# A change to a kernel

A Trainium2 kernel in raw Bass. Each change is traced through the code before it is run; then its result is given, and at the end why.

## The inputs

The reference program's inputs, by name, type and shape:

~~~text
x: float32 [3125, 128]
src: int32 [53125]
dst: int32 [53125]
L0_gnn_W: float32 [128, 128]
L0_gnn_b: float32 [128]
L0_gnn_gamma: float32 [128]
L0_gnn_beta: float32 [128]
L1_gnn_gcn_w: float32 [128, 128]
L1_gnn_gcn_b: float32 [128]
L1_gnn_gat_w: float32 [128, 256]
L1_gnn_att_src: float32 [2, 128]
L1_gnn_att_dst: float32 [2, 128]
L1_gnn_gat_b: float32 [128]
L1_gnn_ln_gamma: float32 [128]
L1_gnn_ln_beta: float32 [128]
L2_gnn_W: float32 [5, 256, 256]
L2_gnn_w_ih: float32 [768, 256]
L2_gnn_w_hh: float32 [768, 256]
L2_gnn_b_ih: float32 [768]
L2_gnn_b_hh: float32 [768]
L2_gnn_l0_w: float32 [256, 384]
L2_gnn_l0_b: float32 [256]
L2_gnn_l1_w: float32 [128, 256]
L2_gnn_l1_b: float32 [128]
L3_gnn_W_map: float32 [128, 128]
L3_gnn_b_map: float32 [128]
L3_gnn_W1: float32 [128, 64]
L3_gnn_att_src1: float32 [8, 8]
L3_gnn_att_dst1: float32 [8, 8]
L3_gnn_b1: float32 [64]
L3_gnn_W2: float32 [64, 128]
L3_gnn_att_src2: float32 [1, 128]
L3_gnn_att_dst2: float32 [1, 128]
L3_gnn_b2: float32 [128]
~~~

## The kernel

This version passes the check below. Parts that the changes do not touch are left out, as marked.

~~~python
from contextlib import ExitStack
import numpy as np
import concourse.bass as bass
from concourse import mybir
F32 = mybir.dt.float32
BF16 = mybir.dt.bfloat16
I32 = mybir.dt.int32
F16 = mybir.dt.float16
ALU = mybir.AluOpType
ACT = mybir.ActivationFunctionType
AX = mybir.AxisListType
P = 128
N = 3125
E = 53125
D = 128
NT = -(-N // P)
NP = NT * P
# ... lines 18 to 21 left out
ER = ET * P // EPR
ETR = EPR // P
REAL = ET + NT - 1
KJ = 8
KP = 59
STEPS = KP * KJ
HEADS = 8
ROWS = 64 + HEADS
# ... lines 30 to 32 left out
NEG = 0.2
EPS = 1e-5
S2 = 256
LAYERS = 5
W = 16
NW = 196
ND = NW * W
ROW = NT * W
# ... lines 41 to 45 left out
BP = BK * BJ
# ... lines 47 to 55 left out
GT = 3
NGC = 8
assert REAL % EG == 0 and REAL % 4 == 0 and ER * EPR == ET * P and REAL - KP < STEPS - KP < REAL
assert ND >= N and BP > BSTEPS and NMC * MC == ND and 2 * HALF == BP
class Chain:
    def __init__(self, nc, name):
        self.nc, self.name = nc, name
        self.done = nc.alloc_semaphore(name + "_done")
# ... lines 64 to 69 left out
    def together(self):
        return _Together(self)
# ... lines 72 to 75 left out
    def op(self, engine, build):
        self._queue(engine, build, 0)
# ... lines 78 to 102 left out
            def _(e):
                emit(e, queues["p"])
            @block.tensor
            def _(e):
                emit(e, queues["t"])
            @block.vector
            def _(e):
                emit(e, queues["v"])
            @block.scalar
            def _(e):
                emit(e, queues["a"])
            @block.sync
            def _(e):
                emit(e, queues["s"])
                for c in chains:
                    wait(e, c, c.counts, (0, 0, 0))
# ... lines 119 to 127 left out
def grid(ap, at, rows, width, pitch=EPR):
    return bass.AP(ap.tensor, ap.offset + at, [[pitch, rows], [1, width]])
def half_way(lo, hi):
    return lo + 4 * ((hi - lo + 4) // 8)
def over_nodes(ap, nt=NT):
    return ap.unsqueeze(1).to_broadcast([ap.shape[0], nt, ap.shape[1]])
def over_features(ap, w):
    return ap.unsqueeze(2).to_broadcast([ap.shape[0], ap.shape[1], w])
class EdgeTables:
    def __init__(self, k, st, ps):
        nc = k.nc
        self.k, self.ps = k, ps
        sb = lambda name, shape, dt=F32: k.sb("tables_" + name, shape, dt, st)
# ... lines 141 to 145 left out
        self.reached = sb("reached", [ER, ETR, STEPS], BF16)
# ... lines 147 to 158 left out
        (self.drawn, self.loaded, self.made, self.stored, self.counted, self.fetched, self.kept, self.turned, self.taken,
         self.placed, self.ended) = (
            nc.alloc_semaphore("tables_" + n) for n in (
                "drawn", "loaded", "made", "stored", "counted", "fetched", "kept", "turned", "taken", "placed", "ended"))
    def gpsimd(self, e):
        small = dict(allow_small_or_imprecise_dtypes=True)
# ... lines 165 to 191 left out
        k, ps, made = self.k, self.ps, self.made
# ... lines 193 to 256 left out
        k, ps = self.k, self.ps
# ... lines 258 to 267 left out
        at = slice(KP - 1, (KJ - 1) * KP, KP)
        e.scalar_tensor_tensor(k.last[:, at], k.valid[:, at], self.tail[:, 0:1], k.last[:, at], ALU.mult, ALU.max)
    def scalar_steps(self, e):
        k, ps = self.k, self.ps
# ... lines 272 to 276 left out
        ps = self.ps
# ... lines 278 to 285 left out
    def tensor_turn(self, e):
        ps, ident = self.ps, self.k.ident
# ... lines 288 to 296 left out
class Kernel:
# ... lines 298 to 300 left out
        self.count = 0
# ... lines 302 to 304 left out
    def sb(self, what, shape, dt=F32, stack=None, side=None):
        return (stack or self.stack).enter_context(self.nc.sbuf_tensor(self.name(what), shape, dt, side=side))
    def far(self, what, shape, dt=F32, stack=None):
        return self.sb(what, shape, dt, stack, "right")
    def dram(self, what, shape, dt=F32):
        return self.nc.dram_tensor(self.name(what), shape, dt, kind="Internal").ap()
    def psum(self, stack, shape=(P, 8, 512)):
        return stack.enter_context(self.nc.psum_tensor(self.name("psum"), list(shape), F32))
    def constants(self):
        sb = self.sb
        self.ident = sb("ident", [P, P])
        self.iota = sb("iota", [P, P])
        self.pidx = sb("pidx", [P, 1])
        self.ones = sb("ones", [P, P])
# ... lines 319 to 324 stand in the diff
        self.lanes = ((Chain(self.nc, "low"), 0, SPLIT), (Chain(self.nc, "high"), SPLIT, NT))
        with c.together():
            c.op("p", lambda e: e.memset(self.ident[:], 0.0))
# ... lines 328 to 334 left out
        with c.together():
            c.op("p", lambda e: e.affine_select(out=self.ident[:], in_=self.ident[:], compare_op=ALU.not_equal,
                                                fill=1.0, base=0, pattern=[[-1, P]], channel_multiplier=1))
# ... lines 338 to 344 stand in the diff
        self.fold_1, self.fold_b = far("fold_1", [P, ROWS + HEADS]), far("fold_b", [P, ROWS + HEADS])
        self.out_r, self.tab_r = far("edge_out_r", [1, STEPS], I32), far("edge_tab_r", [1, STEPS], I32)
        self.floor, self.minus = far("edge_floor", [P, STEPS]), far("edge_minus", [P, STEPS])
        self.src_idx = far("src_idx", [P, STEPS], I32)
        self.valid = far("valid", [P, STEPS])
        self.last = far("last", [P, STEPS])
# ... lines 351 to 354 left out
    def adjacency(self, h, own, parts, norms):
        nc = self.nc
        self.adj = self.dram("adj", [P, NW + SPARE, ROW], F16)
        st = ExitStack()
# ... lines 359 to 362 left out
        tile_i, before = self.sb("node_tile", [P, NT], I32, st), self.sb("node_before", [P, NT], F32, st)
        scale, shift = self.sb("scale", [P, NT], F32, st), self.sb("shift", [P, NT], F32, st)
        dst_rows = self.dram("dst_rows", [NS, SE])
        iota_hot, iota_low = self.sb("iota_hot", [P, ROW], F16, st), self.sb("iota_low", [P, P], F16, st)
        ps = self.psum(st)
# ... lines 368 to 380 left out
    def adjacency_tables(self, ps, keyt, lowt, keep_r, dest_r, seam_r, iota_hot, iota_low, nodes, norm, fold, first_w):
        nc = self.nc
        st = ExitStack()
        sb = lambda *a: self.sb(*a, stack=st)
# ... lines 385 to 392 left out
        reached = sb("reached", [ER, 2, BP], BF16)
# ... lines 394 to 402 left out
        (loaded, stored, fetched, counted, made, turned, taken) = (nc.alloc_semaphore("pairs_" + n) for n in (
            "loaded", "stored", "fetched", "counted", "made", "turned", "taken"))
        drawn, nodes_in = nc.alloc_semaphore("pairs_drawn"), nc.alloc_semaphore("nodes_in")
        node, node_tile, before, dst_rows = nodes
        scale, shift = norm
# ... lines 408 to 413 left out
        numbered, spread, compared, tiled, normed, rooted, listed = (nc.alloc_semaphore("nodes_" + n) for n in (
            "numbered", "spread", "compared", "tiled", "normed", "rooted", "listed"))
        flat = ps[:].rearrange("p b n -> p (b n)")
        with nc.Block() as block:
            @block.gpsimd
            def _(e):
                small = dict(allow_small_or_imprecise_dtypes=True)
                e.iota(tile_no[:], [[1, 2]], base=0, channel_multiplier=2, **small)
                e.iota(step_row[:], [[1, BP]], base=0, channel_multiplier=0, **small)
                e.iota(step_c[:], [[BK, BJ]], base=0, channel_multiplier=1, **small)
                e.iota(hot_f[:], [[P, NT], [WORD, W]], base=0, channel_multiplier=0, **small)
                e.iota(spare_r[:], [[0, -(-BP // SPARE)], [1, SPARE]], base=NW, channel_multiplier=0, **small).then_inc(drawn, 1)
                e.iota(node_row[:], [[1, NP]], base=0, channel_multiplier=0, **small)
                e.iota(node[:], [[P, NT]], base=0, channel_multiplier=1, **small).then_inc(numbered, 1)
                e.wait_ge(made, 7)
                e.wait_ge(stored, 16)
                for j in range(BJ):
                    e.indirect_dma_start(out=rows[:, j, :], out_offset=None, in_=table,
                                         in_offset=bass.IndirectOffsetOnAxis(ap=tile_i[:, j:j + 1], axis=0)
                                         ).then_inc(fetched, 16)
# ... lines 434 to 538 left out
            def _(e):
                e.wait_ge(made, 15)
                e.copy(low_f[:], low_i[:]).then_inc(taken, 1)
                e.wait_ge(turned, 1)
                e.copy(lowt[:], ps[:, 4:6, 0:BP])
                e.wait_ge(normed, 4)
                e.sqrt(scale[:], scale[:]).then_inc(rooted, 1)
# ... lines 546 to 573 left out
    def adjacency_counts(self, ps, keyt, lowt, keep_r, dest_r, seam_r, iota_hot, iota_low, nodes, norm, fold, h, first_w, own,
                         parts, norms):
        nc = self.nc
        st = ExitStack()
# ... lines 578 to 588 left out
        node, node_tile, before, dst_rows = nodes
        scale, shift = norm
        near = self.sb("node_near", [P, NT, SE], F32, st)
        less = self.sb("node_less", [P, DG, SE], BF16, st)
        until, after = self.sb("node_until", [P, NT], F32, st), self.sb("node_after", [P, NT], F32, st)
        step_on = self.sb("node_step_on", [P, 2, P], F32, st)
        brought, under, summed, ended, moved, degree = (nc.alloc_semaphore("degree_" + n) for n in (
# ... lines 596 to 601 left out
        hw_made, hw_taken, rooted, norm_kept, norm_in = (nc.alloc_semaphore("first_" + n) for n in (
            "made", "taken", "rooted", "norm_kept", "norm_in"))
        hw_at = {240 + 11 * n: n for n in range(14)}
        group = lambda n: range(n // 2 * 4, min(NT, n // 2 * 4 + 4))
        folds, kept = nc.alloc_semaphore("fold_made"), nc.alloc_semaphore("fold_kept")
# ... lines 607 to 610 left out
            def _(e):
                for t in range(NT):
                    e.indirect_dma_start(out=near[:, t, :], out_offset=None, in_=dst_rows,
                                         in_offset=bass.IndirectOffsetOnAxis(ap=node_tile[:, t:t + 1], axis=0)
                                         ).then_inc(brought, 16)
# ... lines 616 to 793 left out
        st = ExitStack()
        ps = self.psum(st)
        cols = self.sb("gcn_adj", [P, 2, MC // W, ROW], F16, st)
        sums = self.sb("gcn_sums", [P, NP], F32, st)
        ident_h = self.sb("gcn_ident", [P, P], F16, st)
        moments, mean = self.sb("gcn_moments", [P, NGC, 6], F32, st), self.sb("gcn_mean", [P, 2], F32, st)
        vec = self.sb("gcn_vec", [P, 3], F32, st)
        scale, shift = self.sb("gcn_scale", [P, 1], F32, st), self.sb("gcn_shift", [P, 1], F32, st)
        gamma, beta, bias = (vec[:, i:i + 1] for i in range(3))
        near, far, agg, taken, own_in, seen, normed, rooted, eased, turned, added, given, also = (
            nc.alloc_semaphore("first_" + n) for n in (
                "near", "far", "agg", "taken_sums", "own_in", "seen", "normed", "root", "eased", "turned", "added", "given", "also"))
        loaded = [nc.alloc_semaphore(f"first_loaded{s}") for s in range(2)]
# ... lines 807 to 812 left out
            def _(e):
                for c, (lo, hi) in enumerate(spans):
                    if c >= 2:
                        e.wait_ge(agg, c - 1)
                    e.dma_start(cols[:, c % 2, 0:(hi - lo) // W, :], self.adj[:, lo // W:hi // W, :]).then_inc(loaded[c % 2], 16)
                    if c == 1:
                        for i, n in enumerate(("gamma", "beta", "b")):
                            e.dma_start(vec[:, i:i + 1], self.ins["L0_gnn_" + n].rearrange("(p a) -> p a", a=1)).then_inc(given, 16)
                        n = load(e, also)
                e.wait_ge(also, 16 * n)
            @block.scalar
            def _(e):
                for n in range(NT // grp):
                    at = slice(n * grp, (n + 1) * grp)
                    e.wait_ge(far, n + 1)
                    e.copy(parts[:, at, 1, :], own[:, at, :]).then_inc(near, 1)
                e.wait_ge(normed, 2)
                e.sqrt(scale[:], scale[:]).then_inc(rooted, 1)
                e.wait_ge(normed, 6)
                for q, (t0, t1) in enumerate(pieces):
                    at = slice(t0 * P, min(t1 * P, ND))
                    e.activation(sums[:, at], sums[:, at], ACT.Relu, scale=scale[:, 0:1], bias=shift[:, 0:1]).then_inc(eased, 1)
            @block.vector
            def _(e):
                def add_own(c):
                    e.wait_ge(loaded[c % 2], 16 * (c // 2) + 16)
                    for i, (t, p) in enumerate(tiles[c]):
                        at = cols[:, c % 2, 8 * i:8 * i + p // W, t * W:(t + 1) * W]
                        inst = e.tensor_tensor(at, at, ident_h[:, 0:p].rearrange("p (w n) -> p w n", n=W), ALU.add)
                    inst.then_inc(own_in, 1)
# ... lines 843 to 919 left out
        st = ExitStack()
        bias, gamma, beta = rows
        ps = self.psum(st)
        cols = self.sb("gcn_adj", [P, 2, MC // W, ROW], F16, st)
        sums = self.sb("gcn_sums", [P, 2, MC], F32, st)
        ident_h = self.sb("gcn_ident", [P, P], F16, st)
        stats, both = self.sb("gcn_stats", [P, NT, 6], F32, st), self.sb("gcn_both", [P, NT, 2], F32, st)
        scale, shift = self.sb("gcn_scale", [P, NT], F32, st), self.sb("gcn_shift", [P, NT], F32, st)
        near, far, agg, summed, turned, own_in, begun, steps, rooted, eased, back, kept = (
            nc.alloc_semaphore("second_" + n) for n in (
                "near", "far", "agg", "summed", "turned", "own_in", "begun", "steps", "rooted", "eased", "back", "kept"))
        loaded = [nc.alloc_semaphore(f"second_loaded{s}") for s in range(2)]
# ... lines 932 to 935 left out
            def _(e):
                for c, (lo, hi) in enumerate(spans):
                    if c >= 2:
                        e.wait_ge(agg, c - 1)
                    e.dma_start(cols[:, c % 2, 0:(hi - lo) // W, :], self.adj[:, lo // W:hi // W, :]).then_inc(loaded[c % 2], 16)
# ... lines 941 to 973 left out
                def add_own(c):
                    e.wait_ge(loaded[c % 2], 16 * (c // 2) + 16)
                    for i, (t, p) in enumerate(tiles[c]):
                        at = cols[:, c % 2, 8 * i:8 * i + p // W, t * W:(t + 1) * W]
                        inst = e.tensor_tensor(at, at, ident_h[:, 0:p].rearrange("p (w n) -> p w n", n=W), ALU.add)
                    inst.then_inc(own_in, 1)
# ... lines 980 to 1065 left out
    def run_lanes(self, *others):
        (low, _, _), (high, _, _) = self.lanes
        low.run(high, *others)
    def to_features(self, ps, h, ht, width=D):
        flat = ps[:].rearrange("p b n -> p (b n)")
        for c, lo, hi in self.lanes:
# ... lines 1072 to 1082 left out
    def layer_norm(self, st, x, d, gamma=None, beta=None, taken=None):
        stats = taken if taken is not None else self.sb("stats", [P, NT, 6], F32, st)
        both = self.sb("mean_var", [P, NT, 2], F32, st)
        scale, shift = self.sb("scale", [P, NT], F32, st), self.sb("shift", [P, NT], F32, st)
        for c, lo, hi in self.lanes:
# ... lines 1088 to 1115 left out
    def row(self, name, st, parts=P):
# ... lines 1117 to 1141 left out
        st = ExitStack()
# ... lines 1143 to 1147 left out
        ps = self.psum(st)
        inner = ExitStack()
        h, first = self.sb("h3", [P, NT, D], F32, inner), self.sb("first3", [P, NP], F32, inner)
        flat = ps[:].rearrange("p b n -> p (b n)")
        self.layer_norm(inner, self.x[:], h[:])
        self.to_features(ps, h, first)
        for lane, lo, hi in self.lanes:
            at = slice(lo, hi)
            def product(e, lo=lo, hi=hi):
                for t in range(lo, hi):
                    last = e.matmul(flat[:, t * P:t * P + ROWS + HEADS], first[:, t * P:(t + 1) * P], self.fold_1[:],
                                    start=True, stop=True)
                return last
# ... lines 1161 to 1172 left out
        heads = hx[:, :, 0:64].rearrange("p t (h c) -> p t h c", h=HEADS)
        for lane, lo, hi in self.lanes:
# ... lines 1175 to 1181 left out
    def edge_chunks(self, ps, table, acc, ad, high, tab):
        nc = self.nc
        st = ExitStack()
        floor, minus, out_r, tab_r = self.floor, self.minus, self.out_r, self.tab_r
        begun = nc.alloc_semaphore("edge_begun")
# ... lines 1187 to 1208 left out
        flat = ps[:].rearrange("p b n -> p (b n)")
# ... lines 1210 to 1215 left out
        size = [min(KP, REAL - c * KP) for c in range(KJ)]
        steps = lambda c: slice(c * KP, c * KP + size[c])
        per_step = lambda t: t.unsqueeze(2).to_broadcast([P, t.shape[1], HEADS])
        per_node = lambda t: t.unsqueeze(2).to_broadcast([P, NT, HEADS])
        channels = lambda t: t.unsqueeze(3).to_broadcast([P, t.shape[1], HEADS, 8])
        by_head = lambda t: t.rearrange("p s (h c) -> p s h c", h=HEADS)
        with nc.Block() as block:
            @block.gpsimd
            def _(e):
                for c in range(KJ):
                    if c >= 2:
                        e.wait_ge(summed, c - 1)
                    for s in range(size[c]):
                        k = c * KP + s
                        e.indirect_dma_start(out=rows[:, c % 2, s, 0:ROWS], out_offset=None, in_=table,
                                             in_offset=bass.IndirectOffsetOnAxis(ap=self.src_idx[:, k:k + 1], axis=0)
                                             ).then_inc(fetched[c % 2], 16)
            @block.sync
            def _(e):
                for g in range(groups):
                    if g >= 2:
                        e.wait_ge(hots_t, g - 1)
                    of = self.row_scratch[g * EG * P:(g + 1) * EG * P]
                    e.dma_start(place[:, g % 2, :], of.partition_broadcast(P)).then_inc(placed[g % 2], 16)
# ... lines 1240 to 1388 left out
            def _(e):
# ... lines 1390 to 1394 left out
                for c in range(KJ):
# ... lines 1396 to 1441 left out
                    mm.then_inc(summed, 1)
                for r in out_regs + tab_regs:
                    e.free_register(r)
        nc.clear_and_free_semaphores([
            hots_t, products, added, masks, logits, lines, first, ends_up, ends_in, carries, carries_up, carries_in, second,
            peaks, peaks_up, tops, falls, weights, filled, marks, scaled, offs, hots, zeroed, summed, taken, present, larger,
            rising, eased, joined, begun] + placed + fetched)
        st.close()
# ... lines 1450 to 1456 stand in the diff
        node_a = self.sb("gat_node_a", [P, NT, 2, heads], F32, st)
        q, as2, as8 = (self.sb("gat_" + n, [P, NT, heads], F32, st) for n in ("q", "as2", "as8"))
        wide_d = self.sb("gat_wide_d", [kdim, heads, P], F32, st)
# ... lines 1460 to 1528 stand in the diff
        tiles = [[(t, min(P, hi - t * P)) for t in range(lo // P, -(-hi // P))] for lo, hi in span]
        wide, nt = 4 * P, 4
        total = heads * NT
# ... lines 1532 to 1537 left out
        ad_rows = self.sb("gat_ad_rows", [P, heads, ND], F32, st)
# ... lines 1539 to 1543 left out
        peak = self.sb("gat_peak", [P, heads, nt], F32, st)
        r2 = self.sb("gat_r2", [P, heads, nt], F32, st)
        r2_parts = self.sb("gat_r2_parts", [P, nt, heads, 3], BF16, st)
# ... lines 1547 to 1555 stand in the diff
        dst = node_a[:, :, 1, :].rearrange("p t h -> p h t")
        width = lambda u: span[u][1] - span[u][0]
        items = 9 + heads
# ... lines 1559 to 1567 left out
        turn_at = {first_after(u) + 2 * h: (u, h) for u in range(1, nu) for h in range(heads)}
        def out_at(s, i):
            return 2 * (s % 2) + i // 3, (i % 3) * (D + 1)
# ... lines 1571 to 1579 stand in the diff
                    e.dma_start(cols[:, u % ring, 0:(hi - lo) // W, :], self.adj[:, lo // W:hi // W, :]).then_inc(loaded[u % ring], 16)
                if load:
                    load(e, also)
            @block.vector
            def _(e):
                def add_own(u):
                    e.wait_ge(loaded[u % ring], 16 * (u // ring) + 16)
                    for i, (t, p) in enumerate(tiles[u]):
                        at = cols[:, u % ring, 8 * i:8 * i + p // W, t * W:(t + 1) * W]
                        inst = e.tensor_tensor(at, at, ident_h[:, 0:p].rearrange("p (w n) -> p w n", n=W), ALU.add)
                    inst.then_inc(own, 1)
                def highest(u, j):
                    hi, h = divmod(j, heads)
                    two = j % 2
                    at = acc[:, u % 2, two, 0:width(u)]
# ... lines 1595 to 1602 stand in the diff
                        e.tensor_scalar(on, of, q[:, hi, h:h + 1], None, ALU.min).then_inc(most, 1)
                    else:
                        e.wait_ge(most, u * ends + j - 1)
                        e.scalar_tensor_tensor(on, of, q[:, hi, h:h + 1], on, ALU.min, ALU.max).then_inc(most, 1)
                    if heads == 1 and j == total - 1:
                        e.wait_ge(most, u * ends + total)
                        e.tensor_tensor(acc[:, u % 2, 0, 0:width(u)], acc[:, u % 2, 0, 0:width(u)],
                                        acc[:, u % 2, 1, 0:width(u)], ALU.max).then_inc(most, 1)
                def settle(u, n):
# ... lines 1612 to 1615 left out
                    if n < heads:
                        e.wait_ge(turned, u * heads + n + 1)
# ... lines 1618 to 1640 left out
                def weigh(g):
# ... lines 1642 to 1646 left out
                    e.scalar_tensor_tensor(on(pair, g % 2), on(above, g % 3), 1e30, cols[:, u % ring, 0:width(u) // W, hi * W:(hi + 1) * W],
                                           ALU.min, ALU.mult).then_inc(weighed, 1)
                def keep(s):
                    u, h = divmod(s, heads)
                    e.wait_ge(summed, (s + 1) * NT)
                    if s >= 2:
                        e.wait_ge(kept, s - 1)
# ... lines 1654 to 1656 left out
                    inst.then_inc(inverse, 1)
                    if h == 0:
                        return
                    e.wait_ge(inverse, s + 1)
                    e.wait_ge(kept, s)
                    for i, (t, p) in enumerate(tiles[u]):
                        b, a = out_at(s, i)
# ... lines 1664 to 1677 stand in the diff
                    settle(0, n)
                e.wait_ge(widened, heads * nu)
                e.memset(y[:, NT - 1, :], 0.0)
# ... lines 1681 to 1692 left out
            @block.scalar
            def _(e):
                def relu(g):
# ... lines 1696 to 1704 stand in the diff
                                 scale=1.0 - NEG).then_inc(relus, 1)
                def exp(g):
                    u, h, hi = g // total, g % total // NT, g % NT
                    e.wait_ge(lowered, g + 1)
                    if g >= 3:
                        e.wait_ge(weighed, g - 2)
                    e.activation(above[:, g % 3, 0:width(u)], ps[:, 4 + g % 3, 0:width(u)], ACT.Exp,
                                 bias=as2[:, hi, h:h + 1]).then_inc(exps, 1)
                def narrow(u):
                    w = width(u)
                    e.wait_ge(spread, u + 1)
                    if u >= 2:
                        e.wait_ge(lowered, (u - 1) * total)
                    inst = e.copy(r2_rows[:, u % 2, 0:w], ps[0:3 * heads, 7, 0:w])
                    inst.then_inc(rowed, 1)
                def keep(s):
                    u = s // heads
                    e.wait_ge(inverse, s + 1)
                    for i, (t, p) in enumerate(tiles[u]):
# ... lines 1724 to 1734 stand in the diff
                for g in range(every):
                    if g + 2 < every:
                        relu(g + 2)
# ... lines 1738 to 1745 left out
            def _(e):
                def turn(u, h):
                    e.wait_ge(most, (u + 1) * ends)
# ... lines 1749 to 1761 left out
                def lower(g):
                    u, h, hi = g // total, g % total // NT, g % NT
                    if hi == 0:
                        e.wait_ge(rowed, u + 1)
                    e.wait_ge(relus, g + 1)
                    e.matmul(ps[:, 4 + g % 3, 0:width(u)], pick[:, h, :], r2_rows[:, u % 2, 0:width(u)], start=False, stop=False,
                             skip_group_check=True).then_inc(lowered, 1)
                def total_of(g):
                    s, hi = divmod(g, NT)
                    u, h = divmod(s, heads)
                    e.wait_ge(weighed, g + 1)
                    if hi == 0 and s >= 2:
                        e.wait_ge(kept, s - 1)
                    for i, (t, p) in enumerate(tiles[u]):
                        b, a = out_at(s, i)
# ... lines 1777 to 1792 stand in the diff
                lower(0)
                lower(1)
                for g in range(every):
# ... lines 1796 to 1816 stand in the diff
        w1, stats = self.sb("w1_gcn", [P, D], F32, inner), self.sb("stats1", [P, NT, 6], F32, inner)
        att, prod = self.sb("att", [P, 2, 2 * D], F32, inner), self.sb("prod", [P, 2, 2, D], F32, inner)
        h = self.sb("h0", [P, NT, D], F32, inner)
# ... lines 1820 to 1823 left out
        def load(e, done):
# ... lines 1825 to 1834 left out
        by_feature = self.sb("ht", [P, NP], F32, turn)
        ps = self.psum(turn)
        flat = ps[:].rearrange("p b n -> p (b n)")
# ... lines 1838 to 1840 left out
        for lane, lo, hi in self.lanes:
            at = slice(lo, hi)
            def product(e, lo=lo, hi=hi):
                for t in range(lo, hi):
                    last = e.matmul(by_node[:, t, :], by_feature[:, t * P:(t + 1) * P], w1[:], start=True, stop=True)
                return last
# ... lines 1847 to 1850 left out
        def weights(e, done):
# ... lines 1852 to 1854 left out
            e.wait_ge(done, 2)
            e.tensor_reduce(wa[:], prod[:], AX.X, ALU.add)
# ... lines 1857 to 1863 stand in the diff
        self.whh = self.far("whh", [P, 2, 3 * S2], F32, self.gated_stack)
        self.bih, self.bhh = (self.far(n, [P, 6], F32, self.gated_stack) for n in ("bih", "bhh"))
        def finish(y):
            last = ExitStack()
# ... lines 1868 to 1877 left out
        def load(e, done):
# ... lines 1879 to 1886 left out
    def gated_layer(self):
        nc, c = self.nc, self.c
        st = ExitStack()
# ... lines 1890 to 1912 left out
        ps = self.psum(loop)
        flat = ps[:].rearrange("p b n -> p (b n)")
# ... lines 1915 to 1925 left out
        for lane, lo, hi in self.lanes:
            at, live = slice(lo, hi), slice(lo * P, min(hi * P, ND))
            def turn(e, lo=lo, hi=hi):
                for t in range(lo, hi):
                    last = e.transpose(flat[:, t * P:(t + 1) * P], h[:, t, :], self.ident[:])
# ... lines 1931 to 1950 left out
        ps = self.psum(mlp)
        y1 = self.sb("y1", [P, 2, ND], F32, mlp)
        y2 = self.sb("y2", [P, ND], F32, mlp)
        made, taken, turned, x_in, rest, given, gave, folds, got = (nc.alloc_semaphore("mlp_" + n) for n in (
# ... lines 1955 to 1962 left out
        def weights(e):
# ... lines 1964 to 1981 left out
        flat = ps[:].rearrange("p b n -> p (b n)")
        added = nc.alloc_semaphore("mlp_added")
# ... lines 1984 to 1986 left out
            def _(e):
                edges.gpsimd(e)
            @block.sync
            def _(e):
                edges.sync_loads(e)
                for t, v in ((wm[:], ins["L3_gnn_W_map"]), (w1[:, 0, :], ins["L3_gnn_W1"]), (self.w2[:], ins["L3_gnn_W2"]),
                             (bm[:], ins["L3_gnn_b_map"].rearrange("(p a) -> p a", a=1))):
                    e.dma_start(t, v).then_inc(rest, 16)
                for t, n in ((att1, 1), (att2, 2)):
                    for j, way in enumerate(("src", "dst")):
                        e.dma_start(t[:, j, :], line(ins[f"L3_gnn_att_{way}{n}"]).partition_broadcast(t.shape[0])).then_inc(rest, 16)
                for t, v in ((self.row_1, ins["L3_gnn_b1"]), (self.row_2, ins["L3_gnn_b2"])):
                    e.dma_start(t[:], line(v).partition_broadcast(P)).then_inc(rest, 16)
                e.dma_start(flat_x, away[0, :, :]).then_inc(x_in, 16)
                edges.sync_stores(e)
# ... lines 2002 to 2031 left out
            def _(e):
                for n, (w, m, sources, out, bias) in enumerate(stages):
                    for q in range(NMC):
                        e.wait_ge(made, n * NMC + q + 1)
                        e.activation(out[:, q * MC:(q + 1) * MC], ps[:, q, 0:MC], ACT.Relu, bias=bias).then_inc(taken, 1)
                edges.scalar_steps(e)
            @block.vector
            def _(e):
                edges.vector_rows(e, weights)
                e.wait_ge(x_in, 16)
                for t0, t1, p in ((0, 8, P), (8, 16, P), (16, NT - 1, P), (NT - 1, NT, ND - (NT - 1) * P)):
                    e.wait_ge(turned, t1)
                    inst = e.tensor_tensor(flat_x[0:p, t0 * P:t1 * P], flat_x[0:p, t0 * P:t1 * P], flat[0:p, t0 * P:t1 * P],
                                           ALU.add)
                inst.then_inc(added, 1)
                edges.vector_steps(e)
        mlp.close()
        st.close()
    def gated_steps(self, ps, state, parts, brz, cols, folded, work, load_dense):
        nc = self.nc
        st = ExitStack()
        most = max(min(GT * P * (c + 1), ND) - GT * P * c if c < NGC - 1 else ND - GT * P * c for c in range(NGC))
# ... lines 2054 to 2060 left out
        agg, summed, made, reset, update, tanhs, steps, turned, part, spare, weights = (
            nc.alloc_semaphore("gates_" + w) for w in (
                "agg", "summed", "made", "reset", "update", "tanh", "steps", "turned", "part", "left", "weights"))
        loaded = [nc.alloc_semaphore(f"gates_loaded{b}") for b in range(2)]
        last = LAYERS * NGC
# ... lines 2066 to 2077 left out
        with nc.Block() as block:
            @block.sync
            def _(e):
                for i in range(2, last):
                    lo, hi = span(i)
                    e.wait_ge(agg, i - 1)
                    e.dma_start(cols[:, i % 2, 0:(hi - lo) // W, :], self.adj[:, lo // W:hi // W, :]).then_inc(loaded[i % 2], 16)
                    if i % NGC == 0:
                        e.wait_ge(made, 8 * i)
                        e.dma_start(folded[:].rearrange("p m w -> p (m w)"), self.folded_rows[i // NGC]).then_inc(weights, 16)
                    if i == last - NGC + 2:
                        load_dense(e)
            @block.tensor
            def _(e):
# ... lines 2092 to 2102 left out
                def gates(i):
# ... lines 2104 to 2108 left out
                    for f in range(2):
                        r, hn, z = (slice(g * S2 + f * P, g * S2 + (f + 1) * P) for g in (0, 2, 1))
                        count = 2 * i + f
# ... lines 2112 to 2265 left out
    def gat_gat_layer(self):
        c = self.c
        st = ExitStack()
        b1, b2 = self.row_1, self.row_2
        g = self.sb("g3", [P, NT, 64], F32, st)
        ht = self.sb("ht3", [P, NP], F32, st)
        def elu(heads):
            last = ExitStack()
# ... lines 2274 to 2290 left out
        def finish(v):
            for lane, lo, hi in self.lanes:
                at = slice(lo, hi)
                lane.op("v", lambda e, at=at: e.tensor_tensor(v[:, at, :], v[:, at, :], over_nodes(b2[:], at.stop - at.start), ALU.add))
                lane.op("v", lambda e, at=at: e.tensor_tensor(self.x[:, at, :], self.x[:, at, :], v[:, at, :], ALU.add))
                rows = slice(lo * P, min(hi, NT - 1) * P)
                lane.dma("s", node_rows(self.out[rows, :]), self.x[:, lo:min(hi, NT - 1), :])
# ... lines 2298 to 2304 stand in the diff
    with k.stack:
        k.constants()
# ... lines 2307 to 2325 left out
~~~

## The check

Each version is built for the chip and then run in the instruction-level simulator with its race detector on. The run must end, and the outputs must be finite and agree with the reference within bounds. A version can fail by a data race, a semaphore race, a deadlock, NaN or inf, wrong values, a read of memory that it has not written, or a refusal by the build. The simulator fills memory that was never written with NaN and refuses most reads of bytes that still belong to an earlier tile. The race detector takes semaphore waits and drains, with what follows from them, as order. Queue order serves between TensorE's matmuls and transposes, except in the row-tile case below; on another engine it does not order a compute instruction's write after an earlier compute instruction's read, whatever the distance. It also counts as data races, when nothing orders them, two engines on one PSUM bank and 32-partition quadrant, reads included; two matmuls from different row tiles of one tiling mode into one bank and quadrant; and two Pool instructions in which different Q7 cores both read or both write the same 16 partitions, the cores being counted from each operand's start partition. A wait on an engine's compute instruction covers its earlier compute instructions. Most reads of SBUF or PSUM bytes last written under another tensor's name are refused, padding included.

## Change 1, to the kernel above

~~~diff
--- before.py
+++ after.py
@@ -319,6 +319,7 @@
         self.live = sb("live", [P, P])
         self.dinv = sb("dinv", [P, NT])
         self.x = sb("x", [P, NT, D])
+        self.begun, self.begins = self.nc.alloc_semaphore("begun"), 0
         self.row_scratch = self.dram("row_scratch", [STEPS * P], BF16)
         self.edge_scratch = self.dram("edge_scratch", [ET, 4 * P])
         c = self.c = Chain(self.nc, "c")
@@ -338,7 +339,8 @@
             c.op("v", lambda e: e.memset(self.live[0:LAST, :], 1.0))
     def edge_places(self):
         self.row_2 = self.far("b2", [P, D])
-        self.w2, self.wa2 = self.far("w2", [64, D]), self.far("wa2", [64, 2, 1])
+        self.w_all2 = self.far("w2", [64, D + 2])
+        self.w2, self.wa2 = self.w_all2[:, 0:D], self.w_all2[:, D:D + 2].rearrange("p (a h) -> p a h", a=2)
         self.edge_stack = ExitStack()
         far = lambda *a: self.far(*a, stack=self.edge_stack)
         self.row_1 = far("b1", [P, 64])
@@ -1450,7 +1452,7 @@
     def dense_attend(self, ht, weights, heads, finish, load=None):
         c = self.c
         st = ExitStack()
-        w, wa, _ = weights
+        w, wa = weights
         kdim = w.shape[0]
         h1 = self.sb("gat_h", [P, NT, heads, D + 1], F32, st)
         y = ht[:].rearrange("p (t w) -> p t w", w=D)
@@ -1460,69 +1462,13 @@
         b4, shift = self.sb("gat_b4", [P, heads], F32, st), self.sb("gat_shift", [P, heads], F32, st)
         ident_h = self.sb("ident_h", [P, P], F16, st)
         ps = self.psum(st)
-        inner = ExitStack()
-        size = self.sb("gat_size", [P, heads, NT], F32, inner)
-        most = self.sb("gat_most", [P, heads], F32, inner)
-        spread = self.sb("gat_spread", [P, heads, P], F32, inner)
-        flat = ps[:].rearrange("p b n -> p (b n)")
-        with c.together():
-            c.op("p", lambda e: e.memset(h1[:, :, :, D:D + 1], 1.0))
-            c.op("v", lambda e: e.tensor_copy(ident_h[:], self.ident[:]))
-        for lane, lo, hi in self.lanes:
-            at = slice(lo, hi)
-            for n in range(heads):
-                def product(e, n=n, lo=lo, hi=hi):
-                    for t in range(lo, hi):
-                        last = e.matmul(flat[:, t * P:(t + 1) * P], ht[0:kdim, t * P:(t + 1) * P],
-                                        w[:, n * P:(n + 1) * P], start=True, stop=True)
-                    return last
-                lane.op("t", product)
-                half = half_way(lo, hi)
-                with lane.together():
-                    for engine, t0, t1 in (("v", lo, half), ("a", half, hi)):
-                        lane.op(engine, lambda e, engine=engine, t0=t0, t1=t1, n=n:
-                                (e.copy if engine == "a" else e.tensor_copy)(
-                                    h1[:, t0:t1, n, 0:D], flat[:, t0 * P:t1 * P].rearrange("p (t w) -> p t w", w=P)))
-            bank = 7 if hi == NT else 0
-            def attention(e, lo=lo, hi=hi, bank=bank):
-                for t in range(lo, hi):
-                    last = e.matmul(ps[:, bank, t * 2 * heads:(t + 1) * 2 * heads], ht[0:kdim, t * P:(t + 1) * P],
-                                    wa[:].rearrange("p a h -> p (a h)"), start=True, stop=True)
-                return last
-            lane.op("t", attention)
-            lane.op("v", lambda e, at=at, bank=bank: e.tensor_copy(
-                node_a[:, at, :, :].rearrange("p t a h -> p (t a h)"), ps[:, bank, at.start * 2 * heads:at.stop * 2 * heads]))
-        self.run_lanes(c)
-        source = node_a[:, :, 0, :]
-        per_node = lambda t: t[:].unsqueeze(1).to_broadcast([P, NT, heads])
-        with c.together():
-            c.op("v", lambda e: e.scalar_tensor_tensor(size[:], source.rearrange("p t h -> p h t"), -1.0,
-                                                       source.rearrange("p t h -> p h t"), ALU.mult, ALU.max))
-            c.op("v", lambda e: e.tensor_scalar(as2[:], source, NEG, None, ALU.mult))
-            c.op("v", lambda e: e.tensor_scalar(as8[:], source, 1.0 - NEG, None, ALU.mult))
-            c.op("v", lambda e: e.tensor_copy(wide_d[:], over_features(wa[:, 1, :], P)))
-        c.op("v", lambda e: e.tensor_reduce(most[:], size[:], AX.X, ALU.max))
-        with c.together():
-            for n in range(heads):
-                c.op("v", lambda e, n=n: e.tensor_scalar(spread[:, n, :], self.ident[:], most[:, n:n + 1], None, ALU.mult))
-        c.op("t", lambda e: e.matmul(ps[:, 0, 0:heads * P], self.ones[:], spread[:].rearrange("p h n -> p (h n)"),
-                                     start=True, stop=True))
-        c.op("v", lambda e: e.tensor_reduce(most[:], ps[:, 0, 0:heads * P].rearrange("p (h n) -> p h n", h=heads), AX.X, ALU.max))
-        c.op("v", lambda e: e.tensor_scalar(b4[:], most[:], 1e-30, 4.0, ALU.max, ALU.mult))
-        with c.together():
-            c.op("v", lambda e: e.tensor_scalar(shift[:], b4[:], -0.5 - 2.0 ** -20, None, ALU.mult))
-            c.op("v", lambda e: e.reciprocal(most[:], b4[:]))
-        c.op("v", lambda e: e.tensor_tensor(q[:], source, per_node(most), ALU.mult))
-        c.op("v", lambda e: e.tensor_scalar(q[:], q[:], 0.5, None, ALU.add))
-        c.run()
-        inner.close()
-        self.dense_weights(ps, h1, y, node_a, q, as2, as8, b4, shift, ident_h, wide_d, ht, heads, load)
+        self.dense_weights(ps, h1, y, node_a, q, as2, as8, b4, shift, ident_h, wide_d, ht, w, wa, heads, load)
         finish(y)
         st.close()
-    def dense_weights(self, ps, h1, y, node_a, q, as2, as8, b4, shift, ident_h, wide_d, ht, heads, load):
+    def dense_weights(self, ps, h1, y, node_a, q, as2, as8, b4, shift, ident_h, wide_d, ht, w_all, wa, heads, load):
         nc = self.nc
         st = ExitStack()
-        count = [3, 3, 3, 4, 4, 4, 4]
+        count = [2, 3, 4, 4, 4, 4, 4]
         first = [sum(count[:u]) for u in range(len(count))]
         nu = len(count)
         span = [(P * first[u], min(ND, P * (first[u] + count[u]))) for u in range(nu)]
@@ -1547,9 +1493,19 @@
         above = self.sb("gat_above", [P, 3, wide], F32, st)
         pair = self.sb("gat_pair", [P, 2, wide], F32, st)
         recip = self.sb("gat_recip", [P, 2, nt], F32, st)
+        bound = self.sb("gat_most", [P, heads], F32, st)
+        size = above[:, 0, 0:total].rearrange("p (h t) -> p h t", h=heads)
+        spread_m = pair[:, 0, 0:heads * P].rearrange("p (h n) -> p h n", h=heads)
+        source = node_a[:, :, 0, :]
+        kdim, each = wide_d.shape[0], heads * (D + 2)
+        per_bank = 512 // each
+        group = [(lo, min(NT, lo + per_bank)) for lo in range(0, NT, per_bank)]
+        ng = len(group)
+        by_group = lambda n: ps[:, n % 4, 0:each * (group[n][1] - group[n][0])].rearrange("p (t w) -> p t w", w=each)
+        staged = ng + heads * nu
         names = ("most", "turned", "small", "spread", "rowed", "wide", "copied", "primed", "relus", "lowered", "exps", "weighed",
-                 "summed", "inverse", "kept", "own", "set")
-        most, turned, small, spread, rowed, widened, copied, primed, relus, lowered, exps, weighed, summed, inverse, kept, own, ready = (
+                 "summed", "inverse", "kept", "own", "set", "given", "terms", "step", "reach", "reached")
+        most, turned, small, spread, rowed, widened, copied, primed, relus, lowered, exps, weighed, summed, inverse, kept, own, ready, given, terms, step, reach, reached = (
             nc.alloc_semaphore(self.name("gat_" + n)) for n in names)
         loaded = [nc.alloc_semaphore(self.name(f"gat_loaded{b}")) for b in range(ring)]
         also = nc.alloc_semaphore(self.name("gat_also")) if load else None
@@ -1571,9 +1527,14 @@
         def runs(u):
             full = sum(p == P for t, p in tiles[u])
             return [(0, full, P)] + [(i, i + 1, p) for i, (t, p) in enumerate(tiles[u]) if p < P]
+        self.begins += 1
         with nc.Block() as block:
+            @block.gpsimd
+            def _(e):
+                e.memset(h1[:, :, :, D:D + 1], 1.0).then_inc(self.begun, 1)
             @block.sync
             def _(e):
+                e.wait_ge(self.begun, self.begins)
                 for u, (lo, hi) in enumerate(span):
                     if u >= ring:
                         e.wait_ge(weighed, (u - ring + 1) * total)
@@ -1595,8 +1556,10 @@
                     of = cols[:, u % ring, 0:width(u) // W, hi * W:(hi + 1) * W]
                     on = at.rearrange("p (w n) -> p w n", n=W)
                     if j == 0:
-                        add_own(u)
+                        if u:
+                            add_own(u)
                         e.wait_ge(own, u + 1)
+                        e.wait_ge(step, 8)
                     if j < 2:
                         if u >= 2:
                             e.wait_ge(turned, (u - 1) * heads)
@@ -1664,14 +1627,47 @@
                         inst = e.scalar_tensor_tensor(y[0:p, t, :], ps[0:p, b, a:a + D], recip[0:p, s % 2, i:i + 1], y[0:p, t, :],
                                                       ALU.mult, ALU.add)
                     inst.then_inc(kept, 1)
+                def terms_bound():
+                    for n, (lo, up) in enumerate(group):
+                        e.wait_ge(given, n + 1)
+                        e.tensor_copy(node_a[:, lo:up, :, :].rearrange("p t a h -> p t (a h)"),
+                                      by_group(n)[:, :, heads * D:each]).then_inc(terms, 1)
+                    e.wait_ge(terms, ng)
+                    by_head = source.rearrange("p t h -> p h t")
+                    e.scalar_tensor_tensor(size, by_head, -1.0, by_head, ALU.mult, ALU.max).then_inc(step, 1)
+                    e.wait_ge(step, 1)
+                    e.tensor_reduce(bound[:], size, AX.X, ALU.max).then_inc(step, 1)
+                    e.wait_ge(step, 2)
+                    for n in range(heads):
+                        inst = e.tensor_scalar(spread_m[:, n, :], self.ident[:], bound[:, n:n + 1], None, ALU.mult)
+                    inst.then_inc(reach, 1)
+                    e.tensor_scalar(as2[:], source, NEG, None, ALU.mult)
+                    e.tensor_scalar(as8[:], source, 1.0 - NEG, None, ALU.mult).then_inc(step, 1)
+                    add_own(0)
+                    e.wait_ge(reached, 1)
+                    e.tensor_reduce(bound[:], ps[:, 7, 0:heads * P].rearrange("p (h n) -> p h n", h=heads), AX.X,
+                                    ALU.max).then_inc(step, 1)
+                    e.wait_ge(step, 4)
+                    e.tensor_scalar(b4[:], bound[:], 1e-30, 4.0, ALU.max, ALU.mult).then_inc(step, 1)
+                    e.wait_ge(step, 5)
+                    e.tensor_scalar(shift[:], b4[:], -0.5 - 2.0 ** -20, None, ALU.mult)
+                    e.reciprocal(bound[:], b4[:]).then_inc(step, 1)
+                    e.wait_ge(step, 6)
+                    e.tensor_tensor(q[:], source, over_nodes(bound[:]), ALU.mult).then_inc(step, 1)
+                    e.wait_ge(step, 7)
+                    e.tensor_scalar(q[:], q[:], 0.5, None, ALU.add).then_inc(step, 1)
+                e.wait_ge(self.begun, self.begins)
                 e.memset(high[:], 0.5)
                 e.memset(none_3[:], 0.0)
+                e.tensor_copy(ident_h[:], self.ident[:])
+                e.tensor_copy(wide_d[:], over_features(wa[:, 1, :], P))
                 for h in range(heads):
                     inst = e.tensor_reduce(pick_f[:, h, :], self.ident[0:3 * heads, 3 * h:3 * h + 3].unsqueeze(1).to_broadcast(
                         [3 * heads, P, 3]), AX.X, ALU.add)
                 inst.then_inc(ready, 1)
                 e.wait_ge(ready, 1)
                 e.tensor_copy(pick[:], pick_f[:]).then_inc(ready, 1)
+                terms_bound()
                 for j in range(total):
                     highest(0, j)
                 for n in range(items):
@@ -1696,9 +1692,10 @@
                     u, h, hi = g // total, g % total // NT, g % NT
                     lo, up = span[u]
                     if hi == 0:
-                        e.wait_ge(copied, heads * nu)
+                        e.wait_ge(copied, staged)
                     if g == 0:
                         e.wait_ge(primed, 1)
+                        e.wait_ge(step, 8)
                     if g >= 3:
                         e.wait_ge(exps, g - 2)
                     e.activation(ps[:, 4 + g % 3, 0:up - lo], ad_rows[:, h, lo:up], ACT.Relu, bias=as8[:, hi, h:h + 1],
@@ -1724,11 +1721,17 @@
                         b, a = out_at(s, i)
                         inst = e.mul(y[0:p, t, :], ps[0:p, b, a:a + D], recip[0:p, s % 2, i:i + 1])
                     inst.then_inc(kept, 1)
+                e.wait_ge(self.begun, self.begins)
+                e.activation(above[:, 2, 0:1], self.ones[:, 0:1], ACT.Exp)
+                for n, (lo, up) in enumerate(group):
+                    e.wait_ge(terms, n + 1)
+                    e.copy(h1[:, lo:up, :, 0:D], by_group(n)[:, :, 0:heads * D].rearrange(
+                        "p t (h w) -> p t h w", h=heads)).then_inc(copied, 1)
                 for n in range(heads * nu):
                     h, u = divmod(n, nu)
                     lo, up = span[u]
                     e.wait_ge(widened, n + 1)
-                    e.copy(ad_rows[:, h, lo:up], ps[:, n % 4, 0:up - lo]).then_inc(copied, 1)
+                    e.copy(ad_rows[:, h, lo:up], ps[:, (ng + n) % 4, 0:up - lo]).then_inc(copied, 1)
                 relu(0)
                 relu(1)
                 narrow(0)
@@ -1777,16 +1780,25 @@
                         mm = e.matmul(ps[0:p, b, a:a + D + 1], pair[:, g % 2, i * P:i * P + p], h1[:, hi, h, :],
                                       start=hi == 0 and i % 3 == 0, stop=hi == NT - 1, skip_group_check=True)
                     mm.then_inc(summed, 1)
+                e.wait_ge(self.begun, self.begins)
+                for n, (lo, up) in enumerate(group):
+                    if n >= 4:
+                        e.wait_ge(copied, n - 3)
+                    for t in range(lo, up):
+                        mm = e.matmul(by_group(n)[:, t - lo, :], ht[0:kdim, t * P:(t + 1) * P], w_all[:], start=True, stop=True)
+                    mm.then_inc(given, 1)
                 e.wait_ge(ready, 2)
                 for b in range(3):
                     mm = e.matmul(ps[:, 4 + b, :], pick[:, 0, :], none_3[:], start=True, stop=False, skip_group_check=True)
                 mm.then_inc(primed, 1)
+                e.wait_ge(reach, 1)
+                e.matmul(ps[:, 7, 0:heads * P], self.ones[:], spread_m.rearrange("p h n -> p (h n)"),
+                         start=True, stop=True).then_inc(reached, 1)
                 for n in range(heads * nu):
                     h, u = divmod(n, nu)
                     lo, up = span[u]
-                    if n >= 4:
-                        e.wait_ge(copied, n - 3)
-                    e.matmul(ps[:, n % 4, 0:up - lo], wide_d[:, h, :], ht[0:wide_d.shape[0], lo:up], start=True, stop=True).then_inc(widened, 1)
+                    e.wait_ge(copied, ng + n - 3)
+                    e.matmul(ps[:, (ng + n) % 4, 0:up - lo], wide_d[:, h, :], ht[0:wide_d.shape[0], lo:up], start=True, stop=True).then_inc(widened, 1)
                 for h in range(heads):
                     turn(0, h)
                 rows(0)
@@ -1796,21 +1808,22 @@
                     if g + 2 < every:
                         lower(g + 2)
                     if g == 0:
-                        e.wait_ge(copied, heads * nu)
+                        e.wait_ge(copied, staged)
                     total_of(g)
                     if g in turn_at:
                         turn(*turn_at[g])
                     if g in rows_at:
                         rows(rows_at[g])
         if heads == 2:
-            nc.clear_and_free_semaphores([most, turned, small, spread, rowed, widened, copied, primed, relus, lowered, exps, weighed, summed, inverse, kept, own, ready] + loaded + [also])
+            nc.clear_and_free_semaphores([most, turned, small, spread, rowed, widened, copied, primed, relus, lowered, exps, weighed, summed, inverse, kept, own, ready, given, terms, step, reach, reached] + loaded + [also])
         st.close()
     def gcn_layers(self):
         c, ins = self.c, self.ins
         st = ExitStack()
         self.rows_1 = [self.sb(n, [P, D], F32, st) for n in ("gcn_bias", "ln_gamma", "ln_beta", "gat_bias")]
         ht = self.sb("ht1", [P, NP], F32, st)
-        w, wa = self.sb("gat_w", [P, 2 * D], F32, st), self.sb("gat_wa", [P, 2, 2], F32, st)
+        w_all = self.sb("gat_w", [P, 2 * D + 4], F32, st)
+        w, wa = w_all[:, 0:2 * D], w_all[:, 2 * D:2 * D + 4].rearrange("p (a h) -> p a h", a=2)
         inner = ExitStack()
         parts = self.sb("gcn_parts", [P, NT, 3, D], BF16, inner)
         own = self.sb("own", [P, NT, D], F32, inner)
@@ -1857,7 +1870,7 @@
         self.gcn_second(own, parts, h, ht, self.rows_1[0:3], weights)
         inner.close()
         self.gcn_stack = st
-        return ht, (w, wa, None)
+        return ht, (w_all, wa)
     def two_head_layer(self, ht, weights):
         _, g, b, bias = self.rows_1
         self.gated_stack = ExitStack()
@@ -2298,7 +2311,7 @@
                 if hi == NT:
                     lane.dma("s", self.out[(NT - 1) * P:N, :], self.x[0:LAST, NT - 1, :])
             self.run_lanes()
-        self.dense_attend(ht, (self.w2, self.wa2, None), 1, finish)
+        self.dense_attend(ht, (self.w_all2, self.wa2), 1, finish)
         st.close()
 def build(nc, ins, out):
     k = Kernel(nc, ins, out)
~~~

### Trace

1. Hunks in order.
- `constants`: adds semaphore `begun` and counter `begins`.
- `edge_places`: `w2` and `wa2` become views of one `[64, 130]` tensor.
- `dense_attend`: drops its chain work (h1, node_a, as2, as8, wide_d, b4, shift, q, ident_h) together with `run_lanes(c)` and `c.run()`.
- `dense_weights`: `count` becomes [2,3,4,4,4,4,4]. `bound` is new, `size` is a view of `above` slot 0, and `spread_m` is a view of `pair` slot 0. Groups use banks 0-3. Five semaphores are added.
- Block: gpsimd memsets column D of h1. Every engine waits `begun`. Vector gets `terms_bound`; scalar gets a warm Exp and the h1 copies; tensor gets the group matmuls and the bank 7 matmul.
- The waits on `copied` are rebased and the clear list is extended. `gcn_layers` packs `w_all` as `[P, 260]`, and both callers pass two items.

2. Shapes. With heads=2, `each` = 260, `per_bank` = 1, `ng` = 25, `staged` = 25+14 = 39. With heads=1, `each` = 130, `per_bank` = 3, `ng` = 9 (the last group is tile 24 alone), `staged` = 16. A group takes at most 390 fp32 columns, which is inside the 512 of a bank. `w_all[:]` has 260 or 130 columns, equal to `each`. Columns `heads*D:each` hold (a h), the order in which `node_a` is flattened. `ht[0:kdim]` has K = 128 or 64, matching `w_all`.

3. Is `start=True` on three matmuls in one bank harmful? The Trainium skill states that `first_mm` clears bits and not data, over the bank. Each product is single and complete, so earlier columns keep their data.

4. Ring of banks 0-3. PE increments `given` after group n. Vector waits `given` n+1, copies the terms and increments `terms`. Scalar waits `terms` n+1, copies to h1 and increments `copied`. Vector and scalar therefore never read one bank together. PE at n=4 waits `copied` 1, which is group 0 on bank 0. At n=24 it waits 21, which is group 20, also bank 0. The first widened matmul, n=0, uses bank 25%4 = 1 and waits `copied` 22, which is group 21 on bank 1. The last, n=13, uses bank 38%4 = 2 and waits 35, index 34, bank 2. With heads=1, n=0 uses bank 1 and waits 6, index 5, bank 1. All match, and scalar reads `(ng + n) % 4` too.

5. Can the engines wait in a circle? PE's groups need only `copied`, which needs `terms`, which needs `given` of groups already issued. PE then waits `ready` 2, which vector increments before `terms_bound`. `reach` needs `terms` = ng, and that holds once all groups are issued. Vector's `add_own(0)` needs `loaded[0]`, which sync issues after `begun`. Vector then waits `reached`; PE has only the primed matmuls and `reach` before it. Scalar waits `widened` after its h1 copies. No cycle appears.

6. `step` values: size 1, bound 2, as8 3, reduce from PSUM 4, b4 5, reciprocal 6, q product 7, q sum 8. Each wait names the value just produced. Is the second write of `bound` safe after the `spread_m` reads? `e.wait_ge(reached, 1)` follows from PE's wait on `reach`, incremented by the last spread op, so those reads are over. The reciprocal writes `bound` after step 5, hence after b4's read. The in-place q add follows step 7.

7. Borrowed bytes. `size` occupies `above[:,0,0:50]`; its reader is finished at step 2. Scalar's exp(0) writes slot 0 only after relu(0) has waited `step` 8. `spread_m` in `pair` slot 0 is read by PE; vector waited `reached` 1 before any `weigh`. The warm Exp writes slot 2. exp(2) writes it again after `lowered` 3, which PE gives after `relus` 3, and that relu's completion covers the warm Exp. All views keep their tensors' own names.

8. Bank 7. The matmul waits `reach`; vector reads after `reached`. The next users come through `turn(0, h)`, which waits `most` at `ends`; vector increments that after step 8, so its bank 7 read has ended. Scalar reads the bank after `spread` 1, later still.

9. Early vector writes. `ident_h` and `wide_d` precede the instruction that increments `ready` to 1. Vector's own wait on `ready` 1 covers `ident_h` before `add_own(0)`. PE's wait on `ready` 2 covers `wide_d`. Own count: `add_own(0)` gives 1, and `if u:` prevents a second addition for u=0; u=1 waits `own` 2.

10. Readers of as2, as8 and q: scalar waits `step` 8 at g=0, and `highest` waits 8 at j=0. `b4` and `shift` are finished before that wait too. h1: PE waits `copied` staged before `total_of(0)`, and column D comes from gpsimd before `begun`. The regions 0:D and D:D+1 are disjoint.

11. y shares bytes with ht. `memset(y[:, NT-1, :])` waits `widened` heads*nu. PE issued the group matmuls before those, so their ht reads are covered. `keep(0)` follows `inverse`, which follows `summed`.

12. `begun` is never cleared: call one waits 1, call two waits 2, and only gpsimd increments it. The two-head call's clear list names all five new semaphores. The 22 names unpack into 22 variables.

13. `count` sums to 25. Widths are 256, 384, 512 four times, and 3136-2688 = 448. Trips per unit stay at `total`, independent of width; `nt` = 4 still bounds the slots. The bodies of `settle`, `turn` and `rows` are left out; the printed `runs(u)` and `tiles[u]` adapt.

14. Removed runs: could a caller have left queued chain work that `run_lanes(c)` flushed? `finish` ends in `self.run_lanes()`, and the two-head input comes from a block. The body of `elu` and its caller are left out, so this stays undecided, with nothing printed pointing to a leftover.

15. Legality. Gpsimd touches only SBUF. Vector's stt has both inputs in SBUF at partition 0. `bound` is 8 bytes per partition, while size and spread add no tensors. The matmuls start at partition 0, so there is one row tile.

16. Weighing: no certain fault is found. The riskiest new access is the rotation of banks 0-3 across three engines into the widened stage, closed by `e.wait_ge(copied, ng + n - 3)` and `e.wait_ge(terms, n + 1)`. The residual risk lies in the unseen `elu` and `settle` bodies. The forecast is a pass.

Verdict before the run: it passes the check (chance of passing: 80 in 100).

### Result

The version passed the check. It also gave the right result on a Trainium2 chip.

## Why change 1 passed

A near version failed with a semaphore race:

~~~text
SemaphoreRace: Activation (I-15803) increments semaphore 161:gat_copied_154 from 0 to 1 but is not ordered after Pool (I-13612), which cleared it: on hardware the increment may land before that and be discarded.
~~~

From that version to this one:

~~~diff
--- before.py
+++ after.py
@@ -320,4 +320,5 @@
         self.dinv = sb("dinv", [P, NT])
         self.x = sb("x", [P, NT, D])
+        self.begun, self.begins = self.nc.alloc_semaphore("begun"), 0
         self.row_scratch = self.dram("row_scratch", [STEPS * P], BF16)
         self.edge_scratch = self.dram("edge_scratch", [ET, 4 * P])
@@ -1527,7 +1528,12 @@
             full = sum(p == P for t, p in tiles[u])
             return [(0, full, P)] + [(i, i + 1, p) for i, (t, p) in enumerate(tiles[u]) if p < P]
+        self.begins += 1
         with nc.Block() as block:
+            @block.gpsimd
+            def _(e):
+                e.memset(h1[:, :, :, D:D + 1], 1.0).then_inc(self.begun, 1)
             @block.sync
             def _(e):
+                e.wait_ge(self.begun, self.begins)
                 for u, (lo, hi) in enumerate(span):
                     if u >= ring:
@@ -1651,7 +1657,7 @@
                     e.wait_ge(step, 7)
                     e.tensor_scalar(q[:], q[:], 0.5, None, ALU.add).then_inc(step, 1)
+                e.wait_ge(self.begun, self.begins)
                 e.memset(high[:], 0.5)
                 e.memset(none_3[:], 0.0)
-                e.memset(h1[:, :, :, D:D + 1], 1.0)
                 e.tensor_copy(ident_h[:], self.ident[:])
                 e.tensor_copy(wide_d[:], over_features(wa[:, 1, :], P))
@@ -1716,4 +1722,5 @@
                         inst = e.mul(y[0:p, t, :], ps[0:p, b, a:a + D], recip[0:p, s % 2, i:i + 1])
                     inst.then_inc(kept, 1)
+                e.wait_ge(self.begun, self.begins)
                 e.activation(above[:, 2, 0:1], self.ones[:, 0:1], ACT.Exp)
                 for n, (lo, up) in enumerate(group):
@@ -1774,4 +1781,5 @@
                                       start=hi == 0 and i % 3 == 0, stop=hi == NT - 1, skip_group_check=True)
                     mm.then_inc(summed, 1)
+                e.wait_ge(self.begun, self.begins)
                 for n, (lo, up) in enumerate(group):
                     if n >= 4:
~~~

The easiest place to break was semaphore reuse. Removing `self.run_lanes(c)` and `c.run()` also removed a Pool op, `c.op("p", lambda e: e.memset(h1[:, :, :, D:D + 1], 1.0))`. Those two runs likely ordered the other engines after Pool's earlier clears; part of `Chain.run` is left out.

In the near version Vector did this memset and the block had no Pool instruction. PE's `given`, Vector's `terms` and Activation's `copied` could all advance with none of them ordered after Pool. The message names that pair: Activation (I-15803) raises `gat_copied_154` from 0 to 1, unordered with Pool's clear (I-13612), so the increment may be discarded.

Here Pool runs the memset with `.then_inc(self.begun, 1)` behind its clears, and Sync, Vector, Activation and PE each execute `e.wait_ge(self.begun, self.begins)` before their first increment. `begun` is allocated once in `constants` and is missing from the printed clear list, so it does not need the same protection itself. `self.begins += 1` gives thresholds 1 and 2 for the two calls, so an old count cannot satisfy the second.

The rule comes from the message: an increment of a cleared semaphore must be ordered after the clear.

The trace in hindsight. The forecast was right, but no step closed the decisive risk. Step 12 checked the counts of `begun` (1, then 2) and never asked whether increments of reused semaphores follow Pool's clear. Step 16 put the bank rotation first; its numbers recount correctly.

Step 1: "Every engine waits `begun`" is false: four engines wait, and gpsimd only increments it. Step 5: "PE's groups need only `copied`" is false: they first wait for `begun` at `self.begins`; no cycle results, since Pool's memset waits for nothing printed in the block.

Step 14 rested on the unseen `elu` and caller, and step 13 on unseen bodies of `settle`, `turn` and `rows`; the pass settles those doubts for the simulator, and the chip result was also right.

To carry over. When a change removes a synchronised prelude before a block that uses reallocated semaphores, check that each engine's first increment is still ordered after the engine that cleared them, for instance through a semaphore that is not itself among those cleared.
